# A change to a kernel

A Trainium2 kernel in raw Bass. Each change is traced through the code before it is run; then its result is given, and at the end why.

## The inputs

From the reference program:

~~~python
kernel_name = 'mk_flamingo_gated_d1_seqx_r8_8cf8cb'
~~~

The reference program's inputs, by name, type and shape:

~~~text
x: float32 [32, 64, 512]
ctx_1024: float32 [32, 64, 128]
g_xattn: float32 [1]
g_ffn: float32 [1]
L0_xattn_Wq: float32 [64, 64]
L0_xattn_Wk: float32 [64, 64]
L0_xattn_Wv: float32 [64, 64]
L0_xattn_Wskip: float32 [64, 64]
L0_ffn_kernel: bool [512, 512]
L0_ffn_scale: float32 []
~~~

## The kernel

This version passes the check below.

~~~python
from contextlib import ExitStack
import concourse.bass as bass
from concourse import mybir
F32 = mybir.dt.float32
F16 = mybir.dt.float16
U8 = mybir.dt.uint8
ALU = mybir.AluOpType
ACT = mybir.ActivationFunctionType
AX_X = mybir.AxisListType.X
P = 128
EPS = 1e-5
def live(count):
    return not isinstance(count, int) or count > 0
def flamingo_gated_block(nc, x, ctx, g_xattn, g_ffn, Wq, Wk, Wv, Wskip, signs, scale, out):
    B, C, N = x.shape
    M = ctx.shape[2]
    PAIRS = B * C // P
    NT = N // P
    assert 2 * C == P and M == P and N == 4 * P and PAIRS % 2 == 0 and PAIRS >= 8
    x_pairs = x.rearrange("(t b) c n -> (b c) t n", b=2)
    ctx_pairs = ctx.rearrange("(t b) c m -> (b c) t m", b=2)
    out_pairs = out.rearrange("(t b) c n -> (b c) t n", b=2)
    halves = [slice(0, C), slice(C, 2 * C)]
    with ExitStack() as stack:
        def sbuf(name, shape, dtype=F32):
            return stack.enter_context(nc.sbuf_tensor(name, shape, dtype))
        def bank(name, shape):
            return stack.enter_context(nc.psum_tensor(name, shape, F32))
        def sem(name):
            return stack.enter_context(nc.semaphore(name))
        ident = sbuf("ident", [P, P])
        minus_half = sbuf("minus_half", [P, 2])
        wq_sb = sbuf("wq_sb", [C, C])
        wk_sb = sbuf("wk_sb", [C, C])
        wskip_twice = sbuf("wskip_twice", [C, 2, C])
        wv_twice = sbuf("wv_twice", [C, 2, C])
        gates = sbuf("gates", [P, 4])
        tanh_gates = sbuf("tanh_gates", [P, 2])
        ffn_gain = sbuf("ffn_gain", [P, 1])
        signs_raw = sbuf("signs_raw", [P, NT, N], U8)
        signs_sb = sbuf("signs_sb", [P, NT, N], F16)
        score_w = sbuf("score_w", [P, P])
        skip_w = sbuf("skip_w", [P, P])
        value_w = sbuf("value_w", [P, P])
        x_all = sbuf("x_all", [P, PAIRS, N])
        ctx_in = sbuf("ctx_in", [P, 2, M])
        keys_values = sbuf("keys_values", [P, 2, 2, P])
        up = sbuf("up", [P, 2, N])
        x1 = sbuf("x1", [P, 2, N])
        minus_max = sbuf("minus_max", [P, 2, NT])
        sums = sbuf("sums", [P, 2, NT])
        inv_sums = sbuf("inv_sums", [P, 2, NT])
        probs = sbuf("probs", [P, 2, 2, NT, M])
        probs_t = sbuf("probs_t", [P, 2, 2, N])
        moments = sbuf("moments", [P, 2, 6])
        mean_var = sbuf("mean_var", [P, 2, 2])
        var_eps = sbuf("var_eps", [P, 2])
        minus_mean = sbuf("minus_mean", [P, 2])
        rstd = sbuf("rstd", [P, 2])
        shift = sbuf("shift", [P, 2])
        x1_normed = sbuf("x1_normed", [P, NT, P])
        turned_hi = sbuf("turned_hi", [P, NT, P], F16)
        turned_lo = sbuf("turned_lo", [P, NT, P], F16)
        ps_scores = [bank(f"ps_scores{b}", [P, NT, M]) for b in range(2)]
        ps_probs_t = [bank(f"ps_probs_t{b}", [P, N]) for b in range(2)]
        ps_attn = bank("ps_attn", [P, N])
        ps_turned = bank("ps_turned", [P, NT, P])
        ps_ffn = bank("ps_ffn", [P, N])
        ps_kv = bank("ps_kv", [P, 4, P])
        w_loaded = sem("w_loaded")
        gates_loaded = sem("gates_loaded")
        signs_loaded = sem("signs_loaded")
        x_loaded = [sem(f"x_loaded{k}") for k in range(2)]
        ctx_loaded = [sem(f"ctx_loaded{k}") for k in range(2)]
        stored = sem("stored")
        consts_set = sem("consts_set")
        ident_ready = sem("ident_ready")
        tanh_ready = sem("tanh_ready")
        gain_ready = sem("gain_ready")
        w_products = sem("w_products")
        w_ready = sem("w_ready")
        signs_ready = sem("signs_ready")
        kv_made = sem("kv_made")
        attn_made = sem("attn_made")
        ffn_made = sem("ffn_made")
        x1_turned = sem("x1_turned")
        kv_ready = sem("kv_ready")
        up_ready = sem("up_ready")
        hi_ready = sem("hi_ready")
        probs_t0_ready = sem("probs_t0_ready")
        probs_t1_ready = sem("probs_t1_ready")
        lo_ready = sem("lo_ready")
        x_measured = sem("x_measured")
        x1_ready = sem("x1_ready")
        x1_measured = sem("x1_measured")
        out_ready = sem("out_ready")
        x1_normed_ready = sem("x1_normed_ready")
        scores_made = sem("scores_made")
        max_ready = sem("max_ready")
        exp_ready = sem("exp_ready")
        inv_ready = sem("inv_ready")
        probs_ready = sem("probs_ready")
        probs_turned = sem("probs_turned")
        aggregated = sem("aggregated")
        stats_ready = sem("stats_ready")
        rstd_made = sem("rstd_made")
        norm_ready = sem("norm_ready")
        moments_seen = sem("moments_seen")
        norm_seen = sem("norm_seen")
        block = stack.enter_context(nc.Block())
        def norms_in(t):
            if isinstance(t, int):
                return slice(0 if t + 2 < PAIRS else 1, 2 if t >= 1 else 1)
            return slice(0, 2)
        @block.sync
        def _(sp):
            def load(t, par):
                if live(t - 1):
                    sp.wait_ge(x_measured, t - 1)
                sp.dma_start(x_all[:, t, :], x_pairs[:, t, :]).then_inc(x_loaded[par], 16)
                if live(t - 1):
                    sp.wait_ge(kv_made, t - 1)
                sp.dma_start(ctx_in[:, par, :], ctx_pairs[:, t, :]).then_inc(ctx_loaded[par], 16)
            def store(t):
                sp.wait_ge(out_ready, t + 1)
                sp.dma_start(out_pairs[:, t, :], x_all[:, t, :]).then_inc(stored, 16)
            load(0, 0)
            sp.dma_start(wk_sb[:, :], Wk).then_inc(w_loaded, 16)
            sp.dma_start(wq_sb[:, :], Wq).then_inc(w_loaded, 16)
            load(1, 1)
            for b in range(2):
                sp.dma_start(wv_twice[:, b, :], Wv).then_inc(w_loaded, 16)
                sp.dma_start(wskip_twice[:, b, :], Wskip).then_inc(w_loaded, 16)
            sp.dma_start(signs_raw[:, :, :], signs.rearrange("(k p) f -> p k f", p=P)).then_inc(signs_loaded, 16)
            LAG = 7
            for t in range(2, LAG):
                load(t, t % 2)
            with sp.Fori(LAG, PAIRS - 2, 2) as t:
                for odd in range(2):
                    load(t + odd, (LAG + odd) % 2)
                    store(t + odd - LAG)
            for t in range(PAIRS - 1, PAIRS):
                load(t, t % 2)
            for t in range(PAIRS - 1 - LAG, PAIRS):
                store(t)
            sp.wait_ge(stored, 16 * PAIRS)
        @block.tensor
        def _(pe):
            def kv(t, par):
                pe.wait_ge(ctx_loaded[par], 16 * (t // 2 + 1) if isinstance(t, int) else (t - par) * 8 + 16)
                if live(t):
                    pe.wait_ge(kv_ready, t)
                pe.matmul(ps_kv[:, 0, :], score_w[:, :], ctx_in[:, par, :], start=True, stop=True)
                pe.matmul(ps_kv[:, 1, :], ctx_in[:, par, :], value_w[:, :], start=True, stop=True).then_inc(kv_made, 1)
            def scores(t, b, par):
                if b == 0:
                    pe.wait_ge(up_ready, t + 1)
                    pe.wait_ge(kv_ready, t + 1)
                if live(2 * t + b - 1):
                    pe.wait_ge(exp_ready, 2 * t + b - 1)
                half = halves[b]
                for j in range(NT):
                    mm = pe.matmul(ps_scores[b][:, j, :], up[half, par, j * P:(j + 1) * P],
                                   keys_values[half, par, 0, :], start=True, stop=True)
                mm.then_inc(scores_made, 1)
            def values(t, par):
                pe.wait_ge(probs_t0_ready, t + 1)
                pe.wait_ge(probs_t1_ready, t + 1)
                for b, half in enumerate(halves):
                    mm = pe.matmul(ps_attn[half, :], keys_values[:, par, 1, half], probs_t[:, par, b, :],
                                   start=False, stop=True, skip_group_check=True)
                mm.then_inc(attn_made, 1)
            def ffn(t):
                pe.wait_ge(hi_ready, t + 1)
                pe.wait_ge(lo_ready, t + 1)
                if live(t):
                    pe.wait_ge(out_ready, t)
                for part in (turned_hi, turned_lo):
                    for k in range(NT):
                        mm = pe.matmul(ps_ffn[:, :], part[:, k, :], signs_sb[:, k, :],
                                       start=part is turned_hi and k == 0, stop=part is turned_lo and k == NT - 1)
                mm.then_inc(ffn_made, 1)
            def skip(t, par):
                if live(t):
                    pe.wait_ge(x1_ready, t)
                pe.matmul(ps_attn[:, :], skip_w[:, :], up[:, par, :], start=True, stop=False, skip_group_check=True)
            def turn_probs(t, b, par):
                pe.wait_ge(probs_ready, 2 * t + b + 1)
                for j in range(NT):
                    mm = pe.transpose(ps_probs_t[b][:, j * P:(j + 1) * P], probs[:, par, b, j, :], ident[:, :])
                mm.then_inc(probs_turned, 1)
            def turn_x1(t):
                pe.wait_ge(x1_normed_ready, t + 1)
                for k in range(NT):
                    mm = pe.transpose(ps_turned[:, k, :], x1_normed[:, k, :], ident[:, :])
                mm.then_inc(x1_turned, 1)
            def step(t, par, peeled=True):
                now = not peeled or 0 <= t < PAIRS
                before = not peeled or 1 <= t <= PAIRS
                if now:
                    scores(t, 0, par)
                if before:
                    turn_probs(t - 1, 1, 1 - par)
                if now:
                    scores(t, 1, par)
                if not peeled or t >= 3:
                    ffn(t - 3)
                if before:
                    values(t - 1, 1 - par)
                if not peeled or 2 <= t <= PAIRS + 1:
                    turn_x1(t - 2)
                if not peeled or t + 1 < PAIRS:
                    kv(t + 1, 1 - par)
                if now:
                    turn_probs(t, 0, par)
                    skip(t, par)
            pe.wait_ge(w_loaded, 16 * 6)
            for b, half in enumerate(halves):
                pe.matmul(ps_scores[0][half, 0, half], wk_sb[:, :], wq_sb[:, :], start=True, stop=True)
            pe.wait_ge(ident_ready, 2)
            pe.transpose(ps_scores[0][:, 1, 0:C], wskip_twice[:, :, :].rearrange("o b c -> o (b c)"), ident[0:C, 0:C])
            pe.transpose(ps_scores[0][:, 2, 0:C], wv_twice[:, :, :].rearrange("o b c -> o (b c)"),
                         ident[0:C, 0:C]).then_inc(w_products, 1)
            pe.wait_ge(w_ready, 1)
            kv(0, 0)
            for t in range(0, 3):
                step(t, t % 2)
            pe.wait_ge(signs_ready, 1)
            for t in range(3, 5):
                step(t, t % 2)
            with pe.Fori(5, PAIRS - 2, 2) as t:
                for odd in range(2):
                    step(t + odd, (1 + odd) % 2, peeled=False)
            for t in range(PAIRS - 1, PAIRS + 3):
                step(t, t % 2)
        @block.scalar
        def _(act):
            def head(t):
                act.wait_ge(x1_turned, t + 1)
                if live(t):
                    act.wait_ge(ffn_made, t)
                nc.scalar.activation(turned_hi[:, :, :], ps_turned[:, :, :], ACT.Copy).then_inc(hi_ready, 1)
            def exponentials(t, b, par):
                act.wait_ge(max_ready, 2 * t + b + 1)
                for j in range(NT):
                    last = nc.scalar.activation(probs[:, par, b, j, :], ps_scores[b][:, j, :], ACT.Exp,
                                                bias=minus_max[:, b, j:j + 1], accum_out=sums[:, b, j:j + 1])
                last.then_inc(exp_ready, 1)
            def copy_kv(t, par):
                act.wait_ge(kv_made, t + 1)
                if live(t - 1):
                    act.wait_ge(attn_made, t - 1)
                nc.scalar.activation(keys_values[:, par, :, :], ps_kv[:, 0:2, :], ACT.Copy).then_inc(kv_ready, 1)
            def normalize(t, par):
                act.wait_ge(norm_ready, t + 1)
                nc.scalar.activation(up[:, par, :], x_all[:, t, :], ACT.Identity, bias=shift[:, 0:1],
                                     scale=rstd[:, 0:1]).then_inc(up_ready, 1)
            def copy_probs(t, par):
                act.wait_ge(probs_turned, 2 * t + 1)
                if live(t - 1):
                    act.wait_ge(attn_made, t - 1)
                nc.scalar.activation(probs_t[:, par, 0, :], ps_probs_t[0][:, :], ACT.Copy).then_inc(probs_t0_ready, 1)
            def step(t, par, peeled=True):
                now = not peeled or 0 <= t < PAIRS
                if now:
                    exponentials(t, 0, par)
                    exponentials(t, 1, par)
                if not peeled or t + 1 < PAIRS:
                    normalize(t + 1, 1 - par)
                    copy_kv(t + 1, 1 - par)
                if not peeled or 2 <= t <= PAIRS + 1:
                    head(t - 2)
                if now:
                    copy_probs(t, par)
            act.dma_start(gates[:, 0:1], g_xattn[None, :].broadcast_to([P, 1])).then_inc(gates_loaded, 16)
            act.dma_start(gates[:, 1:2], g_ffn[None, :].broadcast_to([P, 1])).then_inc(gates_loaded, 16)
            act.dma_start(gates[:, 2:3], scale[None, :].broadcast_to([P, 1])).then_inc(gates_loaded, 16)
            act.wait_ge(gates_loaded, 48)
            nc.scalar.activation(tanh_gates[:, :], gates[:, 0:2], ACT.Tanh).then_inc(tanh_ready, 1)
            for t in range(-1, 3):
                step(t, t % 2)
            with act.Fori(3, PAIRS - 2, 2) as t:
                for odd in range(2):
                    step(t + odd, (1 + odd) % 2, peeled=False)
            for t in range(PAIRS - 1, PAIRS + 2):
                step(t, t % 2)
        @block.vector
        def _(dve):
            def rest(t):
                dve.wait_ge(hi_ready, t + 1)
                nc.vector.tensor_tensor(turned_lo[:, :, :], ps_turned[:, :, :], turned_hi[:, :, :],
                                        ALU.subtract).then_inc(lo_ready, 1)
            def maxima(t, b):
                dve.wait_ge(scores_made, 2 * t + b + 1)
                nc.vector.tensor_reduce(minus_max[:, b, :], ps_scores[b][:, :, :], AX_X, ALU.max,
                                        negate=True).then_inc(max_ready, 1)
            def measure_x(t, par):
                dve.wait_ge(x_loaded[par], 16 * (t // 2 + 1) if isinstance(t, int) else (t - par) * 8 + 16)
                nc.vector.bn_stats(moments[:, 0, :], x_all[:, t, :]).then_inc(x_measured, 1)
            def residual(t, par):
                if live(t - 1):
                    dve.wait_ge(out_ready, t - 1)
                dve.wait_ge(attn_made, t + 1)
                nc.vector.tensor_tensor(x1[:, par, :], ps_attn[:, :], x_all[:, t, :], ALU.add).then_inc(x1_ready, 1)
            def measure_x1(t, par):
                dve.wait_ge(x1_ready, t + 1)
                nc.vector.bn_stats(moments[:, 1, :], x1[:, par, :]).then_inc(x1_measured, 1)
            def statistics(t):
                cols = norms_in(t)
                if cols.start == 0:
                    dve.wait_ge(x_measured, t + 3)
                if cols.stop == 2:
                    dve.wait_ge(x1_measured, t)
                if live(t + 2):
                    dve.wait_ge(norm_ready, t + 2)
                dve.sem_inc(moments_seen, 1)
                if cols.start == 0:
                    last = nc.vector.bn_aggr(mean_var[:, 0, :], moments[:, 0, :])
                if cols.stop == 2:
                    last = nc.vector.bn_aggr(mean_var[:, 1, :], moments[:, 1, :])
                last.then_inc(aggregated, 1)
                dve.wait_ge(aggregated, t + 3)
                nc.vector.tensor_scalar(minus_mean[:, cols], mean_var[:, cols, 0], -1.0, None, ALU.mult)
                nc.vector.tensor_scalar(var_eps[:, cols], mean_var[:, cols, 1], EPS, None,
                                        ALU.add).then_inc(stats_ready, 1)
            def invert(t, b):
                if live(2 * t + b - 1):
                    dve.wait_ge(probs_ready, 2 * t + b - 1)
                dve.wait_ge(exp_ready, 2 * t + b + 1)
                nc.vector.reciprocal(inv_sums[:, b, :], sums[:, b, :]).then_inc(inv_ready, 1)
            def result(t, par):
                dve.wait_ge(ffn_made, t + 1)
                nc.vector.scalar_tensor_tensor(out=x_all[:, t, :], in0=ps_ffn[:, :], scalar=ffn_gain[:, 0:1],
                                               in1=x1[:, par, :], op0=ALU.mult, op1=ALU.add).then_inc(out_ready, 1)
            def copy_probs(t, par):
                dve.wait_ge(probs_turned, 2 * t + 2)
                if live(t - 1):
                    dve.wait_ge(attn_made, t - 1)
                nc.vector.tensor_copy(probs_t[:, par, 1, :], ps_probs_t[1][:, :]).then_inc(probs_t1_ready, 1)
            def step(t, par, peeled=True):
                now = not peeled or 0 <= t < PAIRS
                before = not peeled or 1 <= t <= PAIRS
                if now:
                    maxima(t, 0)
                if before:
                    copy_probs(t - 1, 1 - par)
                if now:
                    maxima(t, 1)
                    invert(t, 0)
                if not peeled or t + 2 < PAIRS:
                    measure_x(t + 2, par)
                if not peeled or t >= 3:
                    result(t - 3, 1 - par)
                if before:
                    residual(t - 1, 1 - par)
                if now:
                    invert(t, 1)
                if before:
                    measure_x1(t - 1, 1 - par)
                if not peeled or 2 <= t <= PAIRS + 1:
                    rest(t - 2)
                if not peeled or t <= PAIRS:
                    statistics(t)
            nc.vector.memset(minus_half[:, :], -0.5).then_inc(consts_set, 1)
            for w in (score_w, skip_w, value_w):
                nc.vector.memset(w[:, :], 0.0).then_inc(consts_set, 1)
            step(-2, 0)
            dve.wait_ge(tanh_ready, 1)
            nc.vector.tensor_tensor(ffn_gain[:, :], tanh_gates[:, 1:2], gates[:, 2:3], ALU.mult).then_inc(gain_ready, 1)
            dve.wait_ge(w_products, 1)
            dve.wait_ge(consts_set, 4)
            for half in halves:
                nc.vector.tensor_scalar(score_w[half, half], ps_scores[0][half, 0, half], float(C) ** -0.5, None,
                                        ALU.mult)
                nc.vector.tensor_scalar(skip_w[half, half], ps_scores[0][half, 1, 0:C], tanh_gates[half, 0:1], None,
                                        ALU.mult)
                last = nc.vector.tensor_scalar(value_w[half, half], ps_scores[0][half, 2, 0:C],
                                               tanh_gates[half, 0:1], None, ALU.mult)
            last.then_inc(w_ready, 1)
            dve.wait_ge(gain_ready, 1)
            for t in range(-1, 3):
                step(t, t % 2)
            with dve.Fori(3, PAIRS - 4, 2) as t:
                for odd in range(2):
                    step(t + odd, (1 + odd) % 2, peeled=False)
            for t in range(PAIRS - 3, PAIRS + 3):
                step(t, t % 2)
        @block.gpsimd
        def _(pool):
            def norm_factors(t):
                cols = norms_in(t)
                pool.wait_ge(stats_ready, t + 3)
                if live(t + 2) and (not isinstance(t, int) or t + 1 < PAIRS):
                    pool.wait_ge(up_ready, t + 2)
                nc.gpsimd.tensor_tensor(rstd[:, cols], var_eps[:, cols], minus_half[:, cols],
                                        ALU.pow).then_inc(rstd_made, 1)
                pool.wait_ge(rstd_made, t + 3)
                nc.gpsimd.tensor_tensor(shift[:, cols], minus_mean[:, cols], rstd[:, cols],
                                        ALU.mult).then_inc(norm_ready, 1)
            def normalize_x1(t, par):
                pool.wait_ge(norm_ready, t + 4)
                if live(t):
                    pool.wait_ge(x1_turned, t)
                pool.sem_inc(norm_seen, 1)
                nc.gpsimd.tensor_scalar(x1_normed[:, :, :].rearrange("p k n -> p (k n)"), x1[:, par, :],
                                        rstd[:, 1:2], shift[:, 1:2], ALU.mult, ALU.add).then_inc(x1_normed_ready, 1)
            def divide(t, b, par):
                pool.wait_ge(inv_ready, 2 * t + b + 1)
                nc.gpsimd.tensor_tensor(probs[:, par, b, :, :], probs[:, par, b, :, :],
                                        inv_sums[:, b, :, None].broadcast_to([P, NT, M]),
                                        ALU.mult).then_inc(probs_ready, 1)
            def step(t, par, peeled=True):
                if not peeled or 0 <= t < PAIRS:
                    divide(t, 0, par)
                    divide(t, 1, par)
                if not peeled or t <= PAIRS:
                    norm_factors(t)
                if not peeled or 1 <= t <= PAIRS:
                    normalize_x1(t - 1, 1 - par)
            nc.gpsimd.memset(ident[:, :], 0.0).then_inc(ident_ready, 1)
            pool.wait_ge(ident_ready, 1)
            nc.gpsimd.affine_select(out=ident[:, :], in_=ident[:, :], compare_op=ALU.not_equal, fill=1.0, base=0,
                                    pattern=[[-1, P]], channel_multiplier=1).then_inc(ident_ready, 1)
            pool.wait_ge(consts_set, 1)
            step(-2, 0)
            pool.wait_ge(signs_loaded, 16)
            for k in range(NT):
                last = nc.gpsimd.tensor_scalar(signs_sb[:, k, :], signs_raw[:, k, :], 2.0, -1.0, ALU.mult, ALU.add)
            last.then_inc(signs_ready, 1)
            for t in range(-1, 3):
                step(t, t % 2)
            with pool.Fori(3, PAIRS - 4, 2) as t:
                for odd in range(2):
                    step(t + odd, (1 + odd) % 2, peeled=False)
            for t in range(PAIRS - 3, PAIRS + 2):
                step(t, t % 2)
_INS = ["x", "ctx_1024", "g_xattn", "g_ffn", "L0_xattn_Wq", "L0_xattn_Wk", "L0_xattn_Wv", "L0_xattn_Wskip",
        "L0_ffn_kernel", "L0_ffn_scale"]
def kernel(**inputs):
    import numpy as np
    import concourse.bacc as bacc
    from concourse.bass_utils import run_bass_kernel_spmd as run
    nc = bacc.Bacc("TRN2", target_bir_lowering=False, num_devices=1)
    arrays, args = {}, []
    for name in _INS:
        a = np.ascontiguousarray(inputs[name])
        arrays[f"in_{name}"] = a
        args.append(nc.dram_tensor(f"in_{name}", a.shape, mybir.dt.from_np(a.dtype), kind="ExternalInput").ap())
    shape = inputs["x"].shape
    args.append(nc.dram_tensor("out", shape, F32, kind="ExternalOutput").ap())
    flamingo_gated_block(nc, *args)
    return run(nc, [arrays], core_ids=[0]).results[0]["out"]
~~~

## The check

Each version is built for the chip and then run in the instruction-level simulator with its race detector on. The run must end, and the outputs must be finite and agree with the reference within bounds. A version can fail by a data race, a semaphore race, a deadlock, NaN or inf, wrong values, a read of memory that it has not written, or a refusal by the build. The simulator fills memory that was never written with NaN and refuses most reads of bytes that still belong to an earlier tile.

## Change 1, to the kernel above

~~~diff
--- before.py
+++ after.py
@@ -16,6 +16,7 @@
     M = ctx.shape[2]
     PAIRS = B * C // P
     NT = N // P
+    WARM_UP = 16
     assert 2 * C == P and M == P and N == 4 * P and PAIRS % 2 == 0 and PAIRS >= 8
     x_pairs = x.rearrange("(t b) c n -> (b c) t n", b=2)
     ctx_pairs = ctx.rearrange("(t b) c m -> (b c) t m", b=2)
@@ -114,23 +115,29 @@
             return slice(0, 2)
         @block.sync
         def _(sp):
-            def load(t, par):
+            def load_x(t, par):
                 if live(t - 1):
                     sp.wait_ge(x_measured, t - 1)
                 sp.dma_start(x_all[:, t, :], x_pairs[:, t, :]).then_inc(x_loaded[par], 16)
+            def load_ctx(t, par):
                 if live(t - 1):
                     sp.wait_ge(kv_made, t - 1)
                 sp.dma_start(ctx_in[:, par, :], ctx_pairs[:, t, :]).then_inc(ctx_loaded[par], 16)
+            def load(t, par):
+                load_x(t, par)
+                load_ctx(t, par)
             def store(t):
                 sp.wait_ge(out_ready, t + 1)
                 sp.dma_start(out_pairs[:, t, :], x_all[:, t, :]).then_inc(stored, 16)
-            load(0, 0)
+            load_x(0, 0)
             sp.dma_start(wk_sb[:, :], Wk).then_inc(w_loaded, 16)
             sp.dma_start(wq_sb[:, :], Wq).then_inc(w_loaded, 16)
-            load(1, 1)
-            for b in range(2):
-                sp.dma_start(wv_twice[:, b, :], Wv).then_inc(w_loaded, 16)
-                sp.dma_start(wskip_twice[:, b, :], Wskip).then_inc(w_loaded, 16)
+            load_ctx(0, 0)
+            twice = [C, 2, C]
+            sp.dma_start(wv_twice[:, :, :], Wv[:, None, :].broadcast_to(twice)).then_inc(w_loaded, 16)
+            load_x(1, 1)
+            sp.dma_start(wskip_twice[:, :, :], Wskip[:, None, :].broadcast_to(twice)).then_inc(w_loaded, 16)
+            load_ctx(1, 1)
             sp.dma_start(signs_raw[:, :, :], signs.rearrange("(k p) f -> p k f", p=P)).then_inc(signs_loaded, 16)
             LAG = 7
             for t in range(2, LAG):
@@ -214,15 +221,19 @@
                 if now:
                     turn_probs(t, 0, par)
                     skip(t, par)
-            pe.wait_ge(w_loaded, 16 * 6)
+            pe.wait_ge(ident_ready, 2)
+            for _ in range(WARM_UP):
+                pe.matmul(ps_ffn[:, 0:P], ident[:, :], ident[:, :], start=True, stop=True)
+            pe.wait_ge(w_loaded, 16 * 4)
             for b, half in enumerate(halves):
-                pe.matmul(ps_scores[0][half, 0, half], wk_sb[:, :], wq_sb[:, :], start=True, stop=True)
-            pe.wait_ge(ident_ready, 2)
-            pe.transpose(ps_scores[0][:, 1, 0:C], wskip_twice[:, :, :].rearrange("o b c -> o (b c)"), ident[0:C, 0:C])
-            pe.transpose(ps_scores[0][:, 2, 0:C], wv_twice[:, :, :].rearrange("o b c -> o (b c)"),
-                         ident[0:C, 0:C]).then_inc(w_products, 1)
-            pe.wait_ge(w_ready, 1)
+                mm = pe.matmul(ps_scores[0][half, 0, half], wk_sb[:, :], wq_sb[:, :], start=True, stop=True)
+            mm.then_inc(w_products, 1)
+            for k, w in ((1, wv_twice), (2, wskip_twice)):
+                pe.transpose(ps_scores[0][:, k, 0:C], w[:, :, :].rearrange("o b c -> o (b c)"),
+                             ident[0:C, 0:C]).then_inc(w_products, 1)
+            pe.wait_ge(w_ready, 2)
             kv(0, 0)
+            pe.wait_ge(w_ready, 3)
             for t in range(0, 3):
                 step(t, t % 2)
             pe.wait_ge(signs_ready, 1)
@@ -272,9 +283,6 @@
                     head(t - 2)
                 if now:
                     copy_probs(t, par)
-            act.dma_start(gates[:, 0:1], g_xattn[None, :].broadcast_to([P, 1])).then_inc(gates_loaded, 16)
-            act.dma_start(gates[:, 1:2], g_ffn[None, :].broadcast_to([P, 1])).then_inc(gates_loaded, 16)
-            act.dma_start(gates[:, 2:3], scale[None, :].broadcast_to([P, 1])).then_inc(gates_loaded, 16)
             act.wait_ge(gates_loaded, 48)
             nc.scalar.activation(tanh_gates[:, :], gates[:, 0:2], ACT.Tanh).then_inc(tanh_ready, 1)
             for t in range(-1, 3):
@@ -367,16 +375,13 @@
             step(-2, 0)
             dve.wait_ge(tanh_ready, 1)
             nc.vector.tensor_tensor(ffn_gain[:, :], tanh_gates[:, 1:2], gates[:, 2:3], ALU.mult).then_inc(gain_ready, 1)
-            dve.wait_ge(w_products, 1)
             dve.wait_ge(consts_set, 4)
-            for half in halves:
-                nc.vector.tensor_scalar(score_w[half, half], ps_scores[0][half, 0, half], float(C) ** -0.5, None,
-                                        ALU.mult)
-                nc.vector.tensor_scalar(skip_w[half, half], ps_scores[0][half, 1, 0:C], tanh_gates[half, 0:1], None,
-                                        ALU.mult)
-                last = nc.vector.tensor_scalar(value_w[half, half], ps_scores[0][half, 2, 0:C],
-                                               tanh_gates[half, 0:1], None, ALU.mult)
-            last.then_inc(w_ready, 1)
+            for w, k, factor in ((score_w, 0, None), (value_w, 1, tanh_gates), (skip_w, 2, tanh_gates)):
+                dve.wait_ge(w_products, k + 1)
+                for half in halves:
+                    last = nc.vector.tensor_scalar(w[half, half], ps_scores[0][half, k, half if k == 0 else slice(0, C)],
+                                                   factor[half, 0:1] if k else float(C) ** -0.5, None, ALU.mult)
+                last.then_inc(w_ready, 1)
             dve.wait_ge(gain_ready, 1)
             for t in range(-1, 3):
                 step(t, t % 2)
@@ -417,6 +422,8 @@
                     norm_factors(t)
                 if not peeled or 1 <= t <= PAIRS:
                     normalize_x1(t - 1, 1 - par)
+            for k, scalar in enumerate((g_xattn, g_ffn, scale)):
+                pool.dma_start(gates[:, k:k + 1], scalar[None, :].broadcast_to([P, 1])).then_inc(gates_loaded, 16)
             nc.gpsimd.memset(ident[:, :], 0.0).then_inc(ident_ready, 1)
             pool.wait_ge(ident_ready, 1)
             nc.gpsimd.affine_select(out=ident[:, :], in_=ident[:, :], compare_op=ALU.not_equal, fill=1.0, base=0,
~~~

### Trace

1. Hunks in order.
   - `WARM_UP = 16` is a new constant.
   - SP: `load` is split into `load_x` and `load_ctx`. The order becomes x0, Wk, Wq, ctx0, Wv broadcast, x1, Wskip broadcast, ctx1, signs. `w_loaded` now gets 4 increments of 16.
   - PE start: `ident_ready` is waited on first, then 16 matmuls go into `ps_ffn[:, 0:P]`, then `w_loaded` 64. `w_products` is now raised three times, slots 1 and 2 of `ps_scores[0]` swap contents, and the waits on `w_ready` become 2 and 3.
   - ACT: three gate DMAs leave its queue.
   - DVE: one loop over `score_w`, `value_w`, `skip_w`, each with its own `w_products` wait and its own `w_ready` increment.
   - Pool: the three gate DMAs are issued here, ahead of the ident memset.

2. SP loads. The old count was Wk, Wq and 2×(Wv, Wskip), that is 6×16 = 96. The new count is Wk, Wq, Wv, Wskip, that is 64, and PE waits `16 * 4` = 64. Could 64 be met with one of the four unfinished? Each gives at most 16, so 64 needs all four in full, which is the level at which the Trainium skill says DMA data has landed. `x_loaded[0]`, `x_loaded[1]`, `ctx_loaded[0]` and `ctx_loaded[1]` still receive one increment each for t = 0 and 1. For t = 0 and 1, `live(t - 1)` is false, so no wait is moved. From t = 2 on, `load` issues the same pair in the same order as before.

3. Broadcast sources. `Wv[:, None, :].broadcast_to(twice)` has shape [64, 2, 64], equal to `wv_twice[:, :, :]`. The repeated elements are in the DRAM source; the destination names each element once. The skill allows a repeated source. Both halves of `wv_twice` and `wskip_twice` are written before PE passes 64. This closes.

4. Gate DMAs from Pool. Three DMAs increment `gates_loaded` by 16 each, total 48; ACT's `act.wait_ge(gates_loaded, 48)` remains. DVE reads `gates[:, 2:3]` after `tanh_ready` 1, which ACT raises after its wait for 48. The columns k = 0, 1, 2 are g_xattn, g_ffn, scale as before. Pool's next instructions touch only `ident`, so there is no overlap.

5. Warm-up. `ident` is written by memset (`ident_ready` 1) and affine_select (2); PE waits for 2, so the operand is complete. The output is `ps_ffn[:, 0:P]`, [128, 128] fp32 within one bank, with K = M = N = 128, legal for PE. Who else uses `ps_ffn` early? DVE's `result(0)` reads it only after `ffn_made` 1. `ffn(0)` begins with `start=True` over all 512 columns, so warm-up values and bits do not survive. MATMULs complete in program order per the skill, so the repeated writes to the same columns are ordered.

6. The weight products, by semaphore value. The two matmuls write `ps_scores[0][0:64, 0, 0:64]` and `ps_scores[0][64:128, 0, 64:128]`; the second raises `w_products` to 1. The transpose of `wv_twice` ([64, 128] in, [128, 64] out) writes slot 1 and raises 2; that of `wskip_twice` writes slot 2 and raises 3. DVE uses k = 1 for `value_w` and k = 2 for `skip_w`, which agrees with the swapped slots. For k = 0 the conditional picks `float(C) ** -0.5` without indexing `None`. The values are right if the reads see settled data.

7. Readiness of the weights. `w_ready` is 1 after `score_w`, 2 after `value_w`, 3 after `skip_w`. `kv(0, 0)` uses `score_w` and `value_w`, behind `pe.wait_ge(w_ready, 2)`. `skip(0, 0)` uses `skip_w`, behind 3. The memsets of all three are covered by `consts_set` 4. The first `scores(0, 0, 0)` overwrites `ps_scores[0]` after `w_ready` 3, when DVE's last read of that bank is done. All increments of `w_ready` come from DVE and all of `w_products` from PE, and nothing is cleared, so no wait has an ambiguous source. No cycle: DVE needs PE's three products, PE needs DVE only after issuing them.

8. Does DVE's early read share a bank with PE's later writes? `ps_scores[0]` is `bank(..., [P, NT, M])` with NT = 4 and M = 128: 512 fp32 = 2048 bytes per partition, exactly one bank. Slots 0, 1 and 2 are bytes 0–511, 512–1023 and 1024–1535 of that one bank.

9. What orders them? After the matmul that raises `w_products` to 1, PE goes straight on:
   `pe.transpose(ps_scores[0][:, k, 0:C], ...)` for k = 1 and then k = 2. No PE wait stands between the increment and the transposes; the next is `pe.wait_ge(w_ready, 2)`, after both.
   DVE, on `dve.wait_ge(w_products, 1)`, reads `ps_scores[0][half, 0, half]` for half = 0:64 and 64:128. The k = 1 transpose writes all 128 partitions, hence all four quadrants of the same bank. So DVE's read of slot 0 is unordered with PE's writes of slots 1 and 2. The next trip repeats it: after `w_products` 2, DVE reads slot 1 while PE may be writing slot 2.

10. Could another wait hold DVE back until PE is done? Before the loop DVE waits on `tanh_ready` 1 and `consts_set` 4, plus those inside `step(-2, 0)` (x0 loaded, statistics). Those come from ACT, DVE and SP's x load; none depends on PE's transposes. If the gates land late, DVE might happen to come after them, but that is timing and not an order. In the old text `dve.wait_ge(w_products, 1)` followed the last transpose, since only it carried the increment; that single wait kept the bank PE-free during all six DVE reads. The split removes it.

11. Do disjoint columns excuse it? The Trainium skill's page on PSUM says that a TensorE write and a VectorE read in the same bank and quadrant collide even at disjoint columns, and that the hardware does not arbitrate. The rest of the kernel keeps to this: `rest` waits on `hi_ready` before DVE reads `ps_turned` after ACT, and `scores` increments only after its last of four matmuls. The new start-up is the exception.

12. Weighing. Counts, shapes, slot order, warm-up and gates all close. One fault remains: PE transposes and DVE reads in the single bank of `ps_scores[0]`, with no ordering between `w_products` 1 and 3. It occurs during start-up, ahead of any main-loop step. An order-based detector would report it on any schedule; one that goes by time would need an overlap, which is likely because the transposes follow the increment directly. The forecast is a PSUM bank conflict, reported as a data race.

Verdict before the run: it fails with a data race (chance of passing: 12 in 100).

### Result

The version failed with a data race.

~~~text
PsumBankConflict: PSUM bank conflict (core 0): DVE READ(ps_scores0) and the earlier PE WRITE(ps_scores0) both use PSUM bank 0, partitions 0-31, and nothing orders them: the earlier instruction is PE instruction #20 and engine DVE is only synchronized with PE instructions through #18.
Prior Instruction I-202 :  PE Matmult out=[dt.float32@ps_scores0_set+256:[[512, 128], [1, 64]]] in=[dt.float32@ident_set:[[128, 64], [1, 64]], dt.float32@wskip_twice_set:[[128, 64], [1, 128]]] start_tensor_calc=True stop_tensor_calc=True is_transpose=True tile_size=(64, 128) tile_position=(0, 0)  update:S[w_products]++1
Current Instruction I-808 : DVE TensorScalarPtr wait:S[w_products]>=1 out=[dt.float32@score_w_set:[[128, 64], [1, 64]]] in=[dt.float32@ps_scores0_set:[[512, 64], [1, 64]], 0.125] op0=AluOpType.mult reverse0=False op1=AluOpType.bypass reverse1=False apply_transpose=False is_tensor_scalar_addr=False is_scalar_tensor_tensor=False is_tensor_tensor_scan=False negate_second_output=False 
~~~

## Trying a fix

Step 9 found it: PE instruction #20 is the k = 2 transpose of `wskip_twice`, at +256 in `ps_scores0`. I-808 is DVE's k = 0 read, synchronized only through #18. The three products need separate banks; a later DVE wait would undo the split.

~~~diff
--- before.py
+++ after.py
@@ -69,4 +69,5 @@
         ps_ffn = bank("ps_ffn", [P, N])
         ps_kv = bank("ps_kv", [P, 4, P])
+        products = [ps_scores[0], ps_scores[1], ps_turned]
         w_loaded = sem("w_loaded")
         gates_loaded = sem("gates_loaded")
@@ -230,5 +231,5 @@
             mm.then_inc(w_products, 1)
             for k, w in ((1, wv_twice), (2, wskip_twice)):
-                pe.transpose(ps_scores[0][:, k, 0:C], w[:, :, :].rearrange("o b c -> o (b c)"),
+                pe.transpose(products[k][:, k, 0:C], w[:, :, :].rearrange("o b c -> o (b c)"),
                              ident[0:C, 0:C]).then_inc(w_products, 1)
             pe.wait_ge(w_ready, 2)
@@ -380,5 +381,5 @@
                 dve.wait_ge(w_products, k + 1)
                 for half in halves:
-                    last = nc.vector.tensor_scalar(w[half, half], ps_scores[0][half, k, half if k == 0 else slice(0, C)],
+                    last = nc.vector.tensor_scalar(w[half, half], products[k][half, k, half if k == 0 else slice(0, C)],
                                                    factor[half, 0:1] if k else float(C) ** -0.5, None, ALU.mult)
                 last.then_inc(w_ready, 1)
~~~

Each product now has its own bank, and each `w_products` count covers the last early PE write to the bank that DVE reads. PE reuses those three banks only after `w_ready` 3; `kv(0, 0)`, let through at 2, writes `ps_kv`. No PSUM is added and no count moves. The remaining risk is a second fault in the new loads or the warm-up that this conflict hid, which weighs little. Chance of passing: 90 in 100.

The patched version passed the check.

The pass confirms that a bank per product removes the conflict, with the split `w_products` and `w_ready` counts kept; the patched version was not run on a chip. It cures the fault and gives up no part of the change.

"The three products need separate banks; a later DVE wait would undo the split" is too strong: a `dve.wait_ge(w_products, 3)` ahead of the DVE loop would also order the reads, giving up only the early reads and keeping the three `w_ready` increments.

## Why change 1 failed

The deciding rule is the message's, and the Trainium skill's PSUM page states it too: two engines that may use one bank and quadrant at the same time conflict even at disjoint columns. Before the change the single increment sat on the last transpose, so one wait covered all of PE's early writes. On a chip an overlap would raise `PSUM_COLLISION` and mostly give wrong reads; that was not run.

The trace in hindsight. Steps 8 to 10 decided it, and they hold. The result settles step 12's doubt over the detector: it objects to the missing order, "nothing orders them", and names no overlap in time.

To carry over. When one completion increment on the last PE write is split so that another engine may read earlier results, check whether the later PE writes go to the same PSUM bank and quadrants, whatever columns they use.
